# A change to a kernel

A Trainium2 kernel in Tile for eight cores. Each change is traced through the code before it is run; then its result is given, and at the end why.

## The inputs

From the reference program:

~~~python
kernel_name = 'mk_xattn_seq_d1_seqx_r2_07db13'
_drawn_inputs = setup_float32
def setup_float32(seed: int=0):
    np.random.seed(seed)
    _w = jnp.asarray
    def _rec_inputs():
        import jax
        import jax.numpy as jnp
        _rk = jax.random.key(0)
        x = -7.109e-05 + 0.9999 * jax.random.normal(jax.random.fold_in(_rk, 1), (8, 224, 512), jnp.float32)
        _lenS = 224 - jax.random.randint(jax.random.fold_in(_rk, 7), (8,), 0, max(1, 224 // 4) + 1, jnp.int32)
        _lenS2 = 750 - jax.random.randint(jax.random.fold_in(_rk, 8), (8,), 0, max(1, 750 // 4) + 1, jnp.int32)
        _ctx_1024P = jax.random.normal(jax.random.fold_in(_rk, 11), (8, 16, 512), jnp.float32)
        _ctx_1024c = jax.random.dirichlet(jax.random.fold_in(_rk, 511), 0.3 * jnp.ones((16,), jnp.float32), (8, 750))
        _ctx_1024t = jnp.einsum('bsk,bkd->bsd', _ctx_1024c, _ctx_1024P)
        _ctx_1024t = _ctx_1024t * jax.lax.rsqrt(jnp.mean(jnp.square(_ctx_1024t)) + 1e-12) * 0.953939
        ctx_1024 = -5.72187e-05 + 0.999849 * (_ctx_1024t + 0.3 * jax.random.normal(jax.random.fold_in(_rk, 611), (8, 750, 512), jnp.float32))
        return (x, ctx_1024)
    x, ctx_1024 = _rec_inputs()
    def _L0_xattn_setup():
        import jax, jax.numpy as jnp
        import numpy as np
        TOPK = 10
        NUM_HEADS = 16
        key = jax.random.key(0)
        ks = jax.random.split(key, 8)
        B, N, S, D = (32, 1024, 1024, 512)
        sc = 1.0 / np.sqrt(D)
        return {'base_hidden': jax.random.normal(ks[0], (B, N, D), jnp.float32), 'scaffold_hidden': jax.random.normal(ks[1], (B, S, D), jnp.float32), 'in_proj_w': jax.random.normal(ks[2], (3 * D, D), jnp.float32) * sc, 'in_proj_b': jax.random.normal(ks[3], (3 * D,), jnp.float32) * 0.02, 'out_w': jax.random.normal(ks[4], (D, D), jnp.float32) * sc, 'out_b': jax.random.normal(ks[5], (D,), jnp.float32) * 0.02, 'score_w': jax.random.normal(ks[6], (1, D), jnp.float32) * sc, 'score_b': jax.random.normal(ks[7], (1,), jnp.float32) * 0.02}
    _L0_xattn_all = _L0_xattn_setup()
    _L0_xattn_in = {k: v for k, v in _L0_xattn_all.items() if k in ('in_proj_w', 'in_proj_b', 'out_w', 'out_b', 'score_w', 'score_b')}
    del _L0_xattn_all
    return {'x': x, 'ctx_1024': ctx_1024, 'L0_xattn_in_proj_w': _L0_xattn_in['in_proj_w'], 'L0_xattn_in_proj_b': _L0_xattn_in['in_proj_b'], 'L0_xattn_out_w': _L0_xattn_in['out_w'], 'L0_xattn_out_b': _L0_xattn_in['out_b'], 'L0_xattn_score_w': _L0_xattn_in['score_w'], 'L0_xattn_score_b': _L0_xattn_in['score_b']}
def setup_float32(seed=0):
    import zlib
    import numpy as np
    out = dict(_drawn_inputs(seed))
    spreads = {}
    factors = {'L0_xattn_in_proj_b': 8.0, 'L0_xattn_out_b': 8.0}
    for name, (base, spread) in spreads.items():
        noise = np.random.default_rng([zlib.crc32(name.encode()), seed]).standard_normal(out[name].shape)
        drawn = base * np.exp(spread * noise) if base else spread * noise
        out[name] = jnp.asarray(drawn.astype(out[name].dtype))
    for name, factor in factors.items():
        out[name] = (out[name] * factor).astype(out[name].dtype)
    return out
def setup_inputs():
    return {k: jnp.asarray(v).astype(jnp.bfloat16) for k, v in setup_float32(0).items()}
~~~

## The kernel

This version passes the check below.

~~~python
import numpy as np
import concourse.bass as bass
import concourse.tile as tile
from concourse import mybir
BF = mybir.dt.bfloat16
F32 = mybir.dt.float32
I32 = mybir.dt.int32
U32 = mybir.dt.uint32
ALU = mybir.AluOpType
ACTF = mybir.ActivationFunctionType
AX = mybir.AxisListType
B, N, D, S, H, DH, K = 8, 224, 512, 750, 16, 32, 10
NT = 112
KC = [128] * 5 + [110]
def input_shard_spec():
    return {"ctx_1024": (("core_a", "core_b", "hbm"), None, None)}
def kernel(tc, ins, outs):
    nc = tc.nc
    x, ctx = ins["x"], ins["ctx_1024"]
    w_in, b_in = ins["L0_xattn_in_proj_w"], ins["L0_xattn_in_proj_b"]
    w_out, b_out = ins["L0_xattn_out_w"], ins["L0_xattn_out_b"]
    w_sc = ins["L0_xattn_score_w"]
    out = outs[0]
    scale = 1.0 / np.sqrt(np.float32(DH))
    pid = nc.sync.partition_id()
    with tc.sbuf_pool(name="sb", bufs=1) as sb, tc.psum_pool(name="tp", bufs=2) as tp, tc.psum_pool(
        name="mm", bufs=2
    ) as mm, tc.psum_pool(name="lg", bufs=2) as lg:
        x_sb = sb.tile([NT, 2, D], BF, name="x_sb")
        nc.sync.dma_start(
            out=x_sb[:], in_=x[bass.ds(pid, 1), :, :].rearrange("b (t p) d -> p (b t) d", p=NT)
        )
        ws_row = sb.tile([1, D], BF, name="ws_row")
        nc.scalar.dma_start(out=ws_row[:], in_=w_sc[:, :])
        bin_row = sb.tile([1, 3 * D], BF, name="bin_row")
        nc.scalar.dma_start(out=bin_row[:], in_=b_in[:].rearrange("(o d) -> o d", o=1))
        bo_row = sb.tile([1, D], BF, name="bo_row")
        nc.scalar.dma_start(out=bo_row[:], in_=b_out[:].rearrange("(o d) -> o d", o=1))
        wq_sb = sb.tile([128, 4, D], BF, name="wq_sb")
        nc.scalar.dma_start(out=wq_sb[:], in_=w_in[0:D, :].rearrange("(c p) d -> p c d", p=128))
        c_sb = sb.tile([128, 6, D], BF, name="c_sb")
        nc.sync.dma_start(
            out=c_sb[:, 0:5, :], in_=ctx[0, 0:640, :].rearrange("(c p) d -> p c d", p=128)
        )
        nc.sync.dma_start(out=c_sb[:110, 5, :], in_=ctx[0, 640:750, :])
        wk_sb = sb.tile([128, 4, D], BF, name="wk_sb")
        nc.scalar.dma_start(out=wk_sb[:], in_=w_in[D : 2 * D, :].rearrange("(c p) d -> p c d", p=128))
        wv_sb = sb.tile([128, 4, D], BF, name="wv_sb")
        nc.scalar.dma_start(out=wv_sb[:], in_=w_in[2 * D :, :].rearrange("(c p) d -> p c d", p=128))
        wo_sb = sb.tile([128, 4, D], BF, name="wo_sb")
        nc.scalar.dma_start(out=wo_sb[:], in_=w_out[:, :].rearrange("(c p) d -> p c d", p=128))
        outf = out[:, :, :].rearrange("b n d -> (b n) d")
        nc.sync.dma_start(out=outf, in_=x[:, :, :].rearrange("b n d -> (b n) d"))
        ident = sb.tile([128, 128], BF, name="ident")
        nc.gpsimd.memset(ident[:], 0.0)
        nc.gpsimd.affine_select(
            out=ident[:], in_=ident[:], compare_op=ALU.not_equal, fill=1.0, base=0,
            pattern=[[-1, 128]], channel_multiplier=1,
        )
        ones = sb.tile([1, 128], BF, name="ones")
        nc.vector.memset(ones[:], 1.0)
        eye = sb.tile([NT, 2, N], F32, name="eye")
        nc.gpsimd.memset(eye[:], 0.0)
        low = sb.tile([NT, 2, N], F32, name="low")
        nc.gpsimd.memset(low[:], 1.0)
        for t in range(2):
            nc.gpsimd.affine_select(
                out=eye[:, t, :], in_=eye[:, t, :], compare_op=ALU.not_equal, fill=1.0, base=t * NT,
                pattern=[[-1, N]], channel_multiplier=1,
            )
            nc.gpsimd.affine_select(
                out=low[:, t, :], in_=low[:, t, :], compare_op=ALU.is_gt, fill=0.0, base=t * NT,
                pattern=[[-1, N]], channel_multiplier=1,
            )
        iota10 = sb.tile([NT, K], F32, name="iota10")
        nc.gpsimd.iota(iota10[:], pattern=[[1, K]], base=0, channel_multiplier=0,
                       allow_small_or_imprecise_dtypes=True)
        rowid = sb.tile([NT, 2], BF, name="rowid")
        nc.gpsimd.iota(rowid[:], pattern=[[NT, 2]], base=0, channel_multiplier=1,
                       allow_small_or_imprecise_dtypes=True)
        boff_i = sb.tile([80, 1], I32, name="boff_i")
        nc.gpsimd.iota(boff_i[:], pattern=[[0, 1]], base=0, channel_multiplier=1)
        boff = sb.tile([80, 1], F32, name="boff")
        nc.gpsimd.memset(boff[:], 0.0)
        for r in range(1, 8):
            step = sb.tile([80, 1], F32, name=f"step{r}")
            nc.gpsimd.memset(step[:], float(N))
            nc.gpsimd.affine_select(
                out=step[:], in_=step[:], compare_op=ALU.is_ge, fill=0.0, base=-10 * r,
                pattern=[[0, 1]], channel_multiplier=1,
            )
            nc.gpsimd.tensor_add(boff[:], boff[:], step[:])
        hm = sb.tile([128, 4, K], F32, name="hm")
        nc.gpsimd.memset(hm[:], 0.0)
        for j in range(4):
            nc.gpsimd.memset(hm[32 * j : 32 * j + 32, j, :], 1.0)
        def transpose_in(dst, src, nch, rows):
            for k in range(nch):
                r = rows[k]
                ps = tp.tile([128, 4, 128], BF, name="tps")
                for c in range(4):
                    nc.tensor.transpose(ps[:, c, :r], src[:r, k, c * 128 : (c + 1) * 128], ident[:r, :r])
                off = sum(rows[:k])
                eng = nc.vector.tensor_copy if k % 2 == 0 else nc.scalar.copy
                eng(dst[:, :, off : off + r], ps[:, :, :r])
        xT = sb.tile([128, 4, N], BF, name="xT")
        transpose_in(xT, x_sb, 2, [NT, NT])
        wrep = sb.tile([128, 4, 128], BF, name="wrep")
        ps = mm.tile([128, 4, 128], F32, name="mmps")
        for c in range(4):
            nc.tensor.matmul(ps[:, c, :], lhsT=ws_row[:, c * 128 : (c + 1) * 128], rhs=ones[:], start=True, stop=True)
        nc.vector.tensor_copy(wrep[:], ps[:])
        srow = mm.tile([128, N], F32, name="mmps")
        for c in range(4):
            nc.tensor.matmul(srow[:], lhsT=wrep[:, c, :], rhs=xT[:, c, :], start=(c == 0), stop=(c == 3))
        sval = sb.tile([NT, 2], F32, name="sval")
        gt = sb.tile([NT, 2], F32, name="gt")
        eq = sb.tile([NT, 2], F32, name="eq")
        rank = sb.tile([NT, 2], F32, name="rank")
        onehot = sb.tile([NT, 2, K], BF, name="onehot")
        for t in range(2):
            junk = sb.tile([NT, N], F32, name=f"junk{t}")
            nc.vector.scalar_tensor_tensor(
                out=junk[:], in0=srow[:NT, :], scalar=1.0, in1=eye[:, t, :], op0=ALU.mult, op1=ALU.mult,
                accum_out=sval[:, t : t + 1],
            )
            junk2 = sb.tile([NT, N], F32, name=f"junk2{t}")
            nc.vector.tensor_scalar(
                out=junk2[:], in0=srow[:NT, :], scalar1=sval[:, t : t + 1], scalar2=0.0, op0=ALU.is_gt, op1=ALU.add,
                accum_out=gt[:, t : t + 1],
            )
            junk3 = sb.tile([NT, N], F32, name=f"junk3{t}")
            nc.vector.scalar_tensor_tensor(
                out=junk3[:], in0=srow[:NT, :], scalar=sval[:, t : t + 1], in1=low[:, t, :], op0=ALU.is_equal,
                op1=ALU.mult, accum_out=eq[:, t : t + 1],
            )
        nc.vector.tensor_add(rank[:], gt[:], eq[:])
        for t in range(2):
            nc.vector.tensor_scalar(
                out=onehot[:, t, :], in0=iota10[:], scalar1=rank[:, t : t + 1], scalar2=None, op0=ALU.is_equal,
            )
        ips = mm.tile([K, 1], F32, name="mmps")
        for t in range(2):
            nc.tensor.matmul(ips[:], lhsT=onehot[:, t, :], rhs=rowid[:, t : t + 1], start=(t == 0), stop=(t == 1))
        idx_mine = sb.tile([K, 1], F32, name="idx_mine")
        nc.vector.tensor_copy(idx_mine[:], ips[:])
        wqT = sb.tile([128, 4, D], BF, name="wqT")
        transpose_in(wqT, wq_sb, 4, [128] * 4)
        qall = sb.tile([NT, 2, D], BF, name="qall")
        for t in range(2):
            ps = mm.tile([NT, D], F32, name="mmps")
            nc.tensor.matmul(ps[:], lhsT=ones[:, :NT], rhs=bin_row[:, 0:D], start=True, stop=False)
            for c in range(4):
                nc.tensor.matmul(ps[:], lhsT=xT[:, c, t * NT : (t + 1) * NT], rhs=wqT[:, c, :], start=False, stop=(c == 3))
            nc.scalar.copy(qall[:, t, :], ps[:])
        cT = sb.tile([128, 4, S], BF, name="cT")
        transpose_in(cT, c_sb, 6, KC)
        qps = mm.tile([128, 4, K], F32, name="mmps")
        for g in range(4):
            for t in range(2):
                nc.tensor.matmul(qps[:, g, :], lhsT=qall[:, t, g * 128 : (g + 1) * 128], rhs=onehot[:, t, :],
                                 start=(t == 0), stop=(t == 1))
        qbd = sb.tile([128, 4, 4, K], BF, name="qbd")
        for g in range(4):
            nc.vector.tensor_tensor(
                out=qbd[:, g, :, :], in0=qps[:, g, :].unsqueeze(1).to_broadcast([128, 4, K]),
                in1=hm[:], op=ALU.mult,
            )
        qk = sb.tile([128, 4, 160], BF, name="qk")
        for half in range(2):
            ps = mm.tile([128, 2, 160], F32, name="mmps")
            for cc in range(2):
                c = half * 2 + cc
                for g in range(4):
                    nc.tensor.matmul(ps[:, cc, g * 40 : (g + 1) * 40], lhsT=wk_sb[:, g, c * 128 : (c + 1) * 128],
                                     rhs=qbd[:, g, :, :], start=True, stop=True)
            (nc.vector.tensor_copy if half == 0 else nc.scalar.copy)(qk[:, half * 2 : half * 2 + 2, :], ps[:])
        wvT = sb.tile([128, 4, D], BF, name="wvT")
        transpose_in(wvT, wv_sb, 4, [128] * 4)
        woT = sb.tile([128, 4, D], BF, name="woT")
        transpose_in(woT, wo_sb, 4, [128] * 4)
        pT = sb.tile([128, 6, 160], BF, name="pT")
        for h in range(2):
            L = lg.tile([80, 2, 512], F32, name="L")
            Lf = L[:].rearrange("p a b -> p (a b)")
            for (lo, n) in ((0, 512), (512, 238)):
                for c in range(4):
                    nc.tensor.matmul(Lf[:, lo : lo + n], lhsT=qk[:, c, h * 80 : (h + 1) * 80], rhs=cT[:, c, lo : lo + n],
                                     start=(c == 0), stop=(c == 3))
            mx = sb.tile([80, 1], F32, name=f"mx{h}")
            nc.vector.tensor_reduce(out=mx[:], in_=Lf[:, 0:S], axis=AX.X, op=ALU.max)
            nmx = sb.tile([80, 1], F32, name=f"nmx{h}")
            nc.vector.tensor_scalar_mul(nmx[:], mx[:], -float(scale))
            P = sb.tile([80, S], BF, name=f"P{h}")
            den = sb.tile([80, 1], F32, name=f"den{h}")
            nc.scalar.activation(P[:], Lf[:, 0:S], ACTF.Exp, bias=nmx[:], scale=float(scale), accum_out=den[:])
            rden = sb.tile([80, 1], F32, name=f"rden{h}")
            nc.vector.reciprocal(rden[:], den[:])
            dg = sb.tile([80, 80], BF, name=f"dg{h}")
            nc.vector.tensor_scalar(out=dg[:], in0=ident[:80, :80], scalar1=rden[:], scalar2=None, op0=ALU.mult)
            ps = mm.tile([128, 6, 80], F32, name="mmps")
            for k in range(6):
                r = KC[k]
                nc.tensor.matmul(ps[:r, k, :], lhsT=P[:, k * 128 : k * 128 + r], rhs=dg[:], start=True, stop=True)
            nc.vector.tensor_copy(pT[:, 0:5, h * 80 : (h + 1) * 80], ps[:, 0:5, :])
            nc.scalar.copy(pT[:110, 5, h * 80 : (h + 1) * 80], ps[:110, 5, :])
        uT = sb.tile([128, 4, 160], BF, name="uT")
        for half in range(2):
            ps = mm.tile([128, 2, 160], F32, name="mmps")
            for cc in range(2):
                c = half * 2 + cc
                for k in range(6):
                    r = KC[k]
                    nc.tensor.matmul(ps[:, cc, :], lhsT=c_sb[:r, k, c * 128 : (c + 1) * 128], rhs=pT[:r, k, :],
                                     start=(k == 0), stop=(k == 5))
            (nc.vector.tensor_copy if half == 0 else nc.scalar.copy)(uT[:, half * 2 : half * 2 + 2, :], ps[:])
        ops = mm.tile([128, 4, 4, K], F32, name="mmps")
        for g in range(4):
            nc.tensor.matmul(ops[:, g, :, :], lhsT=bin_row[:, 2 * D + g * 128 : 2 * D + (g + 1) * 128], rhs=ones[:, :40],
                             start=True, stop=False)
            for c in range(4):
                nc.tensor.matmul(ops[:, g, :, :], lhsT=wvT[:, c, g * 128 : (g + 1) * 128], rhs=uT[:, c, g * 40 : (g + 1) * 40],
                                 start=False, stop=(c == 3))
        oT = sb.tile([128, 4, K], BF, name="oT")
        for j in range(4):
            nc.vector.tensor_copy(oT[32 * j : 32 * j + 32, :, :], ops[32 * j : 32 * j + 32, :, j, :])
        fps = mm.tile([K, D], F32, name="mmps")
        nc.tensor.matmul(fps[:], lhsT=ones[:, :K], rhs=bo_row[:], start=True, stop=False)
        for c in range(4):
            nc.tensor.matmul(fps[:], lhsT=oT[:, c, :], rhs=woT[:, c, :], start=False, stop=(c == 3))
        mine = sb.tile([K, D], BF, name="mine")
        nc.vector.tensor_copy(mine[:], fps[:])
        idx_all = sb.tile([80, 1], F32, name="idx_all")
        rows_all = sb.tile([80, D], BF, name="rows_all")
        with tc.collective(replica_groups=[list(range(8))], shared_outs=[idx_all[:], rows_all[:]], sems=2) as cc:
            i0 = cc.remote_dma_broadcast_einops(idx_all[:], idx_mine[:], remote_sem=cc.sems[0], repeat="R q f -> S (R q) f")
            i1 = cc.remote_dma_broadcast_einops(rows_all[:], mine[:], remote_sem=cc.sems[1], repeat="R q f -> S (R q) f")
            cc.wait_inc(cc.sems[0], i0, acquire=[idx_all[:]])
            cc.wait_inc(cc.sems[1], i1, acquire=[rows_all[:]])
        idx_i = sb.tile([80, 1], U32, name="idx_i")
        nc.vector.tensor_tensor(out=idx_i[:], in0=idx_all[:], in1=boff[:], op=ALU.add)
        nc.gpsimd.indirect_dma_start(
            out=outf, out_offset=bass.IndirectOffsetOnAxis(ap=idx_i[:, :1], axis=0),
            in_=rows_all[:], in_offset=None,
        )
~~~

## The check

Each version is built for the chip and then run in the instruction-level simulator with its race detector on. The run must end, and the outputs must be finite and agree with the reference within bounds. A version can fail by a data race, a semaphore race, a deadlock, NaN or inf, wrong values, a read of memory that it has not written, or a refusal by the build. The simulator fills memory that was never written with NaN and refuses most reads of bytes that still belong to an earlier tile. Tile gives a tile its slot at its first write; tiles of one tag take their slots in the order in which the code first writes them, while other ready work may be reordered; a deadlock over slots is found when the kernel is built.

## Change 1, to the kernel above

~~~diff
--- before.py
+++ after.py
@@ -4,16 +4,19 @@
 from concourse import mybir
 BF = mybir.dt.bfloat16
 F32 = mybir.dt.float32
-I32 = mybir.dt.int32
 U32 = mybir.dt.uint32
 ALU = mybir.AluOpType
 ACTF = mybir.ActivationFunctionType
 AX = mybir.AxisListType
+ET = mybir.EngineType
 B, N, D, S, H, DH, K = 8, 224, 512, 750, 16, 32, 10
 NT = 112
 KC = [128] * 5 + [110]
+KOFF = [128 * i for i in range(6)]
+SA = 384
 def input_shard_spec():
-    return {"ctx_1024": (("core_a", "core_b", "hbm"), None, None)}
+    eight = ("core_a", "core_b", "hbm")
+    return {"ctx_1024": (eight, None, None), "L0_xattn_out_w": (("core_a", "core_b"), "hbm")}
 def kernel(tc, ins, outs):
     nc = tc.nc
     x, ctx = ins["x"], ins["ctx_1024"]
@@ -21,225 +24,262 @@
     w_out, b_out = ins["L0_xattn_out_w"], ins["L0_xattn_out_b"]
     w_sc = ins["L0_xattn_score_w"]
     out = outs[0]
-    scale = 1.0 / np.sqrt(np.float32(DH))
-    pid = nc.sync.partition_id()
-    with tc.sbuf_pool(name="sb", bufs=1) as sb, tc.psum_pool(name="tp", bufs=2) as tp, tc.psum_pool(
-        name="mm", bufs=2
-    ) as mm, tc.psum_pool(name="lg", bufs=2) as lg:
+    outf = out[:, :, :].rearrange("b n d -> (b n) d")
+    scale = float(1.0 / np.sqrt(np.float32(DH)))
+    v, a, pe, gp, sp = nc.vector, nc.scalar, nc.tensor, nc.gpsimd, nc.sync
+    with tc.sbuf_pool(name="sb", bufs=1) as sb, tc.psum_pool(name="lg", bufs=2) as lg, tc.psum_pool(
+        name="tp", bufs=2
+    ) as tp, tc.psum_pool(name="mm", bufs=2) as mm, tc.manual_schedule(
+        engines={ET.PE, ET.DVE, ET.Activation, ET.SP, ET.Pool}
+    ):
         x_sb = sb.tile([NT, 2, D], BF, name="x_sb")
-        nc.sync.dma_start(
-            out=x_sb[:], in_=x[bass.ds(pid, 1), :, :].rearrange("b (t p) d -> p (b t) d", p=NT)
-        )
+        wq_sb = sb.tile([128, 4, D], BF, name="wq_sb")
+        wk_sb = sb.tile([128, 4, D], BF, name="wk_sb")
+        wv_sb = sb.tile([128, 256], BF, name="wv_sb")
+        wo_sb = sb.tile([128, 256], BF, name="wo_sb")
+        c_sb = sb.tile([128, 6, D], BF, name="c_sb")
         ws_row = sb.tile([1, D], BF, name="ws_row")
-        nc.scalar.dma_start(out=ws_row[:], in_=w_sc[:, :])
         bin_row = sb.tile([1, 3 * D], BF, name="bin_row")
-        nc.scalar.dma_start(out=bin_row[:], in_=b_in[:].rearrange("(o d) -> o d", o=1))
         bo_row = sb.tile([1, D], BF, name="bo_row")
-        nc.scalar.dma_start(out=bo_row[:], in_=b_out[:].rearrange("(o d) -> o d", o=1))
-        wq_sb = sb.tile([128, 4, D], BF, name="wq_sb")
-        nc.scalar.dma_start(out=wq_sb[:], in_=w_in[0:D, :].rearrange("(c p) d -> p c d", p=128))
-        c_sb = sb.tile([128, 6, D], BF, name="c_sb")
-        nc.sync.dma_start(
-            out=c_sb[:, 0:5, :], in_=ctx[0, 0:640, :].rearrange("(c p) d -> p c d", p=128)
-        )
-        nc.sync.dma_start(out=c_sb[:110, 5, :], in_=ctx[0, 640:750, :])
-        wk_sb = sb.tile([128, 4, D], BF, name="wk_sb")
-        nc.scalar.dma_start(out=wk_sb[:], in_=w_in[D : 2 * D, :].rearrange("(c p) d -> p c d", p=128))
-        wv_sb = sb.tile([128, 4, D], BF, name="wv_sb")
-        nc.scalar.dma_start(out=wv_sb[:], in_=w_in[2 * D :, :].rearrange("(c p) d -> p c d", p=128))
-        wo_sb = sb.tile([128, 4, D], BF, name="wo_sb")
-        nc.scalar.dma_start(out=wo_sb[:], in_=w_out[:, :].rearrange("(c p) d -> p c d", p=128))
-        outf = out[:, :, :].rearrange("b n d -> (b n) d")
-        nc.sync.dma_start(out=outf, in_=x[:, :, :].rearrange("b n d -> (b n) d"))
+        pid_a = a.partition_id()
+        wq_d = w_in[0:D, :].rearrange("(c p) d -> p c d", p=128)
+        wk_d = w_in[D : 2 * D, :].rearrange("(c p) d -> p c d", p=128)
+        c_d = ctx[0, 0:640, :].rearrange("(c p) d -> p c d", p=128)
+        sp.dma_start(out=wq_sb[:, 0:2, :], in_=wq_d[:, 0:2, :])
+        sp.dma_start(out=wq_sb[:, 2:3, :], in_=wq_d[:, 2:3, :])
+        a.dma_start(out=x_sb[:], in_=x[bass.ds(pid_a, 1), :, :].rearrange("b (t p) d -> p (b t) d", p=NT))
+        a.dma_start(out=wv_sb[:], in_=w_in[bass.ds((pid_a // 2) * 128 + 2 * D, 128), bass.ds((pid_a % 2) * 256, 256)])
+        sp.dma_start(out=wq_sb[:, 3:4, :], in_=wq_d[:, 3:4, :])
+        sp.dma_start(out=wo_sb[:], in_=w_out[:, :])
+        sp.dma_start(out=c_sb[:, 0:2, :], in_=c_d[:, 0:2, :])
+        sp.dma_start(out=c_sb[:, 2:5, :], in_=c_d[:, 2:5, :])
+        sp.dma_start(out=wk_sb[:], in_=wk_d)
+        sp.dma_start(out=c_sb[:110, 5, :], in_=ctx[0, 640:750, :])
+        pid_s = sp.partition_id()
+        sp.dma_start(out=nc.ap_or_oob(outf, pid_s == 0), in_=x[:, :, :].rearrange("b n d -> (b n) d"))
+        zt = sb.tile([128, 512], BF, name="zt")
+        v.memset(zt[:], 0.0)
         ident = sb.tile([128, 128], BF, name="ident")
-        nc.gpsimd.memset(ident[:], 0.0)
-        nc.gpsimd.affine_select(
-            out=ident[:], in_=ident[:], compare_op=ALU.not_equal, fill=1.0, base=0,
-            pattern=[[-1, 128]], channel_multiplier=1,
-        )
+        v.memset(ident[:], 0.0)
         ones = sb.tile([1, 128], BF, name="ones")
-        nc.vector.memset(ones[:], 1.0)
-        eye = sb.tile([NT, 2, N], F32, name="eye")
-        nc.gpsimd.memset(eye[:], 0.0)
-        low = sb.tile([NT, 2, N], F32, name="low")
-        nc.gpsimd.memset(low[:], 1.0)
-        for t in range(2):
-            nc.gpsimd.affine_select(
-                out=eye[:, t, :], in_=eye[:, t, :], compare_op=ALU.not_equal, fill=1.0, base=t * NT,
-                pattern=[[-1, N]], channel_multiplier=1,
-            )
-            nc.gpsimd.affine_select(
-                out=low[:, t, :], in_=low[:, t, :], compare_op=ALU.is_gt, fill=0.0, base=t * NT,
-                pattern=[[-1, N]], channel_multiplier=1,
-            )
+        v.memset(ones[:], 1.0)
+        onesb = sb.tile([128, 128], BF, name="onesb")
+        v.memset(onesb[:], 1.0)
+        thr = sb.tile([NT, 2, N], F32, name="thr")
+        v.memset(thr[:], -1e-37)
+        seg = sb.tile([80, 7], F32, name="seg")
+        v.memset(seg[:], float(N))
+        hm = sb.tile([128, 4, K], F32, name="hm")
+        v.memset(hm[:], 0.0)
+        for j in range(4):
+            v.memset(hm[32 * j : 32 * j + 32, j, :], scale)
+        gp.affine_select(out=ident[:], in_=ident[:], compare_op=ALU.not_equal, fill=1.0, base=0,
+                         pattern=[[-1, 128]], channel_multiplier=1)
+        gp.dma_start(out=ws_row[:], in_=w_sc[:, :])
+        gp.dma_start(out=bin_row[:], in_=b_in[:].rearrange("(o d) -> o d", o=1))
+        for t in range(2):
+            gp.affine_select(out=thr[:, t, :], in_=thr[:, t, :], compare_op=ALU.is_gt, fill=0.0, base=t * NT,
+                             pattern=[[-1, N]], channel_multiplier=1)
         iota10 = sb.tile([NT, K], F32, name="iota10")
-        nc.gpsimd.iota(iota10[:], pattern=[[1, K]], base=0, channel_multiplier=0,
-                       allow_small_or_imprecise_dtypes=True)
+        gp.iota(iota10[:], pattern=[[1, K]], base=0, channel_multiplier=0, allow_small_or_imprecise_dtypes=True)
         rowid = sb.tile([NT, 2], BF, name="rowid")
-        nc.gpsimd.iota(rowid[:], pattern=[[NT, 2]], base=0, channel_multiplier=1,
-                       allow_small_or_imprecise_dtypes=True)
-        boff_i = sb.tile([80, 1], I32, name="boff_i")
-        nc.gpsimd.iota(boff_i[:], pattern=[[0, 1]], base=0, channel_multiplier=1)
-        boff = sb.tile([80, 1], F32, name="boff")
-        nc.gpsimd.memset(boff[:], 0.0)
-        for r in range(1, 8):
-            step = sb.tile([80, 1], F32, name=f"step{r}")
-            nc.gpsimd.memset(step[:], float(N))
-            nc.gpsimd.affine_select(
-                out=step[:], in_=step[:], compare_op=ALU.is_ge, fill=0.0, base=-10 * r,
-                pattern=[[0, 1]], channel_multiplier=1,
-            )
-            nc.gpsimd.tensor_add(boff[:], boff[:], step[:])
-        hm = sb.tile([128, 4, K], F32, name="hm")
-        nc.gpsimd.memset(hm[:], 0.0)
-        for j in range(4):
-            nc.gpsimd.memset(hm[32 * j : 32 * j + 32, j, :], 1.0)
-        def transpose_in(dst, src, nch, rows):
-            for k in range(nch):
-                r = rows[k]
-                ps = tp.tile([128, 4, 128], BF, name="tps")
-                for c in range(4):
-                    nc.tensor.transpose(ps[:, c, :r], src[:r, k, c * 128 : (c + 1) * 128], ident[:r, :r])
-                off = sum(rows[:k])
-                eng = nc.vector.tensor_copy if k % 2 == 0 else nc.scalar.copy
-                eng(dst[:, :, off : off + r], ps[:, :, :r])
+        gp.iota(rowid[:], pattern=[[NT, 2]], base=0, channel_multiplier=1, allow_small_or_imprecise_dtypes=True)
+        gp.dma_start(out=bo_row[:], in_=b_out[:].rearrange("(o d) -> o d", o=1))
+        gp.affine_select(out=seg[:], in_=seg[:], compare_op=ALU.is_ge, fill=0.0, base=-10,
+                         pattern=[[-10, 7]], channel_multiplier=1)
+        warm = lg.tile([128, 512], F32, name="warm", tag="L")
+        def dummy(n, width=512):
+            for _ in range(n):
+                pe.matmul(warm[:, :width], lhsT=zt[:, 0:128], rhs=zt[:, :width], start=True, stop=True)
+        def t_group(src, k, r, pool=None, tag="tps"):
+            ps = (pool or tp).tile([128, 4, 128], BF, name="tps", tag=tag)
+            for c in range(4):
+                pe.transpose(ps[:, c, :r], src[:r, k, c * 128 : (c + 1) * 128], ident[:r, :r])
+            return ps
+        vcopy, acopy = v.tensor_copy, a.copy
+        wqT = sb.tile([128, 4, D], BF, name="wqT")
         xT = sb.tile([128, 4, N], BF, name="xT")
-        transpose_in(xT, x_sb, 2, [NT, NT])
+        cT = sb.tile([128, 4, S], BF, name="cT")
+        dummy(3)
+        ps0 = t_group(wq_sb, 0, 128)
+        acopy(wqT[:, :, 0:128], ps0[:])
+        ps1 = t_group(wq_sb, 1, 128)
+        acopy(wqT[:, :, 128:256], ps1[:])
         wrep = sb.tile([128, 4, 128], BF, name="wrep")
-        ps = mm.tile([128, 4, 128], F32, name="mmps")
+        wps = mm.tile([128, 4, 128], F32, name="mmps", tag="mm")
         for c in range(4):
-            nc.tensor.matmul(ps[:, c, :], lhsT=ws_row[:, c * 128 : (c + 1) * 128], rhs=ones[:], start=True, stop=True)
-        nc.vector.tensor_copy(wrep[:], ps[:])
-        srow = mm.tile([128, N], F32, name="mmps")
+            pe.matmul(wps[:, c, :], lhsT=ws_row[:, c * 128 : (c + 1) * 128], rhs=ones[:], start=True, stop=True)
+        vcopy(wrep[:], wps[:])
+        ps = t_group(wq_sb, 2, 128)
+        acopy(wqT[:, :, 256:384], ps[:])
+        px0 = t_group(x_sb, 0, NT, lg, "L")
+        px1 = t_group(x_sb, 1, NT)
+        vcopy(xT[:, :, 0:NT], px0[:, :, :NT])
+        acopy(xT[:, :, NT:N], px1[:, :, :NT])
+        ps = t_group(wq_sb, 3, 128)
+        srow = mm.tile([NT, N], F32, name="srow", tag="mm")
         for c in range(4):
-            nc.tensor.matmul(srow[:], lhsT=wrep[:, c, :], rhs=xT[:, c, :], start=(c == 0), stop=(c == 3))
+            pe.matmul(srow[:], lhsT=wrep[:, c, :NT], rhs=xT[:, c, :], start=(c == 0), stop=(c == 3))
+        acopy(wqT[:, :, 384:512], ps[:])
         sval = sb.tile([NT, 2], F32, name="sval")
-        gt = sb.tile([NT, 2], F32, name="gt")
-        eq = sb.tile([NT, 2], F32, name="eq")
         rank = sb.tile([NT, 2], F32, name="rank")
         onehot = sb.tile([NT, 2, K], BF, name="onehot")
         for t in range(2):
-            junk = sb.tile([NT, N], F32, name=f"junk{t}")
-            nc.vector.scalar_tensor_tensor(
-                out=junk[:], in0=srow[:NT, :], scalar=1.0, in1=eye[:, t, :], op0=ALU.mult, op1=ALU.mult,
-                accum_out=sval[:, t : t + 1],
-            )
-            junk2 = sb.tile([NT, N], F32, name=f"junk2{t}")
-            nc.vector.tensor_scalar(
-                out=junk2[:], in0=srow[:NT, :], scalar1=sval[:, t : t + 1], scalar2=0.0, op0=ALU.is_gt, op1=ALU.add,
-                accum_out=gt[:, t : t + 1],
-            )
-            junk3 = sb.tile([NT, N], F32, name=f"junk3{t}")
-            nc.vector.scalar_tensor_tensor(
-                out=junk3[:], in0=srow[:NT, :], scalar=sval[:, t : t + 1], in1=low[:, t, :], op0=ALU.is_equal,
-                op1=ALU.mult, accum_out=eq[:, t : t + 1],
-            )
-        nc.vector.tensor_add(rank[:], gt[:], eq[:])
-        for t in range(2):
-            nc.vector.tensor_scalar(
-                out=onehot[:, t, :], in0=iota10[:], scalar1=rank[:, t : t + 1], scalar2=None, op0=ALU.is_equal,
-            )
-        ips = mm.tile([K, 1], F32, name="mmps")
-        for t in range(2):
-            nc.tensor.matmul(ips[:], lhsT=onehot[:, t, :], rhs=rowid[:, t : t + 1], start=(t == 0), stop=(t == 1))
+            junk = sb.tile([NT, NT], F32, name=f"junk{t}")
+            v.scalar_tensor_tensor(out=junk[:], in0=srow[:, t * NT : (t + 1) * NT], scalar=1.0, in1=ident[:NT, :NT],
+                                   op0=ALU.mult, op1=ALU.mult, accum_out=sval[:, t : t + 1])
+        for t in range(2):
+            junk = sb.tile([NT, N], F32, name=f"junkb{t}")
+            v.scalar_tensor_tensor(out=junk[:], in0=srow[:], scalar=sval[:, t : t + 1], in1=thr[:, t, :],
+                                   op0=ALU.subtract, op1=ALU.is_gt, accum_out=rank[:, t : t + 1])
+        for t in range(2):
+            v.tensor_scalar(out=onehot[:, t, :], in0=iota10[:], scalar1=rank[:, t : t + 1], scalar2=None,
+                            op0=ALU.is_equal)
+        wvo = sb.tile([128, 2, 2, 128], BF, name="wvo")
+        ps = tp.tile([128, 2, 2, 128], BF, name="tps", tag="tps")
+        for i, src in enumerate((wv_sb, wo_sb)):
+            for c in range(2):
+                pe.transpose(ps[:, i, c, :], src[:, c * 128 : (c + 1) * 128], ident[:])
+        acopy(wvo[:], ps[:])
+        def c_group(k, eng, pool=None, tag="tps"):
+            r = KC[k]
+            ps = t_group(c_sb, k, r, pool, tag)
+            eng(cT[:, :, KOFF[k] : KOFF[k] + r], ps[:, :, :r])
+        c_group(0, acopy)
+        c_group(1, acopy)
+        dummy(2)
+        xs_ps = mm.tile([128, 4, K], F32, name="xs_ps", tag="mm")
+        for c in range(4):
+            for t in range(2):
+                pe.matmul(xs_ps[:, c, :], lhsT=x_sb[:, t, c * 128 : (c + 1) * 128], rhs=onehot[:, t, :],
+                          start=(t == 0), stop=(t == 1))
+        xsT = sb.tile([128, 4, K], BF, name="xsT")
+        vcopy(xsT[:], xs_ps[:])
+        ips = mm.tile([K, 1], F32, name="ips", tag="mm")
+        for t in range(2):
+            pe.matmul(ips[:], lhsT=onehot[:, t, :], rhs=rowid[:, t : t + 1], start=(t == 0), stop=(t == 1))
         idx_mine = sb.tile([K, 1], F32, name="idx_mine")
-        nc.vector.tensor_copy(idx_mine[:], ips[:])
-        wqT = sb.tile([128, 4, D], BF, name="wqT")
-        transpose_in(wqT, wq_sb, 4, [128] * 4)
-        qall = sb.tile([NT, 2, D], BF, name="qall")
-        for t in range(2):
-            ps = mm.tile([NT, D], F32, name="mmps")
-            nc.tensor.matmul(ps[:], lhsT=ones[:, :NT], rhs=bin_row[:, 0:D], start=True, stop=False)
+        vcopy(idx_mine[:], ips[:])
+        qps = mm.tile([128, 4, K], F32, name="qps", tag="mm")
+        for g in range(4):
+            pe.matmul(qps[:, g, :], lhsT=bin_row[:, g * 128 : (g + 1) * 128], rhs=ones[:, :K], start=True, stop=False)
             for c in range(4):
-                nc.tensor.matmul(ps[:], lhsT=xT[:, c, t * NT : (t + 1) * NT], rhs=wqT[:, c, :], start=False, stop=(c == 3))
-            nc.scalar.copy(qall[:, t, :], ps[:])
-        cT = sb.tile([128, 4, S], BF, name="cT")
-        transpose_in(cT, c_sb, 6, KC)
-        qps = mm.tile([128, 4, K], F32, name="mmps")
-        for g in range(4):
-            for t in range(2):
-                nc.tensor.matmul(qps[:, g, :], lhsT=qall[:, t, g * 128 : (g + 1) * 128], rhs=onehot[:, t, :],
-                                 start=(t == 0), stop=(t == 1))
+                pe.matmul(qps[:, g, :], lhsT=wqT[:, c, g * 128 : (g + 1) * 128], rhs=xsT[:, c, :],
+                          start=False, stop=(c == 3))
         qbd = sb.tile([128, 4, 4, K], BF, name="qbd")
-        for g in range(4):
-            nc.vector.tensor_tensor(
-                out=qbd[:, g, :, :], in0=qps[:, g, :].unsqueeze(1).to_broadcast([128, 4, K]),
-                in1=hm[:], op=ALU.mult,
-            )
+        v.tensor_tensor(out=qbd[:], in0=qps[:].unsqueeze(2).to_broadcast([128, 4, 4, K]),
+                        in1=hm[:].unsqueeze(1).to_broadcast([128, 4, 4, K]), op=ALU.mult)
+        c_group(2, acopy)
+        c_group(3, vcopy)
+        c_group(4, acopy)
         qk = sb.tile([128, 4, 160], BF, name="qk")
-        for half in range(2):
-            ps = mm.tile([128, 2, 160], F32, name="mmps")
-            for cc in range(2):
-                c = half * 2 + cc
-                for g in range(4):
-                    nc.tensor.matmul(ps[:, cc, g * 40 : (g + 1) * 40], lhsT=wk_sb[:, g, c * 128 : (c + 1) * 128],
-                                     rhs=qbd[:, g, :, :], start=True, stop=True)
-            (nc.vector.tensor_copy if half == 0 else nc.scalar.copy)(qk[:, half * 2 : half * 2 + 2, :], ps[:])
-        wvT = sb.tile([128, 4, D], BF, name="wvT")
-        transpose_in(wvT, wv_sb, 4, [128] * 4)
-        woT = sb.tile([128, 4, D], BF, name="woT")
-        transpose_in(woT, wo_sb, 4, [128] * 4)
-        pT = sb.tile([128, 6, 160], BF, name="pT")
+        for hf in range(2):
+            kps = mm.tile([128, 4, 80], F32, name="kps", tag="mm")
+            for c in range(4):
+                for gg in range(2):
+                    g = 2 * hf + gg
+                    pe.matmul(kps[:, c, gg * 40 : gg * 40 + 40], lhsT=wk_sb[:, g, c * 128 : (c + 1) * 128],
+                              rhs=qbd[:, g, :, :], start=True, stop=True)
+            (vcopy if hf == 0 else acopy)(qk[:, :, hf * 80 : hf * 80 + 80], kps[:])
+        c_group(5, vcopy)
+        P = [sb.tile([80, S], BF, name=f"P{h}") for h in range(2)]
+        den2 = [sb.tile([80, 2], F32, name=f"den2{h}") for h in range(2)]
+        pieces = ((0, SA), (SA, S - SA))
         for h in range(2):
-            L = lg.tile([80, 2, 512], F32, name="L")
-            Lf = L[:].rearrange("p a b -> p (a b)")
-            for (lo, n) in ((0, 512), (512, 238)):
+            L = lg.tile([80, 2, 512], F32, name="L", tag="L")
+            m2 = sb.tile([80, 2], F32, name=f"m2{h}")
+            nmx = sb.tile([80, 1], F32, name=f"nmx{h}")
+            for i, (lo, n) in enumerate(pieces):
                 for c in range(4):
-                    nc.tensor.matmul(Lf[:, lo : lo + n], lhsT=qk[:, c, h * 80 : (h + 1) * 80], rhs=cT[:, c, lo : lo + n],
-                                     start=(c == 0), stop=(c == 3))
-            mx = sb.tile([80, 1], F32, name=f"mx{h}")
-            nc.vector.tensor_reduce(out=mx[:], in_=Lf[:, 0:S], axis=AX.X, op=ALU.max)
-            nmx = sb.tile([80, 1], F32, name=f"nmx{h}")
-            nc.vector.tensor_scalar_mul(nmx[:], mx[:], -float(scale))
-            P = sb.tile([80, S], BF, name=f"P{h}")
-            den = sb.tile([80, 1], F32, name=f"den{h}")
-            nc.scalar.activation(P[:], Lf[:, 0:S], ACTF.Exp, bias=nmx[:], scale=float(scale), accum_out=den[:])
-            rden = sb.tile([80, 1], F32, name=f"rden{h}")
-            nc.vector.reciprocal(rden[:], den[:])
-            dg = sb.tile([80, 80], BF, name=f"dg{h}")
-            nc.vector.tensor_scalar(out=dg[:], in0=ident[:80, :80], scalar1=rden[:], scalar2=None, op0=ALU.mult)
-            ps = mm.tile([128, 6, 80], F32, name="mmps")
-            for k in range(6):
-                r = KC[k]
-                nc.tensor.matmul(ps[:r, k, :], lhsT=P[:, k * 128 : k * 128 + r], rhs=dg[:], start=True, stop=True)
-            nc.vector.tensor_copy(pT[:, 0:5, h * 80 : (h + 1) * 80], ps[:, 0:5, :])
-            nc.scalar.copy(pT[:110, 5, h * 80 : (h + 1) * 80], ps[:110, 5, :])
-        uT = sb.tile([128, 4, 160], BF, name="uT")
-        for half in range(2):
-            ps = mm.tile([128, 2, 160], F32, name="mmps")
-            for cc in range(2):
-                c = half * 2 + cc
-                for k in range(6):
-                    r = KC[k]
-                    nc.tensor.matmul(ps[:, cc, :], lhsT=c_sb[:r, k, c * 128 : (c + 1) * 128], rhs=pT[:r, k, :],
-                                     start=(k == 0), stop=(k == 5))
-            (nc.vector.tensor_copy if half == 0 else nc.scalar.copy)(uT[:, half * 2 : half * 2 + 2, :], ps[:])
-        ops = mm.tile([128, 4, 4, K], F32, name="mmps")
-        for g in range(4):
-            nc.tensor.matmul(ops[:, g, :, :], lhsT=bin_row[:, 2 * D + g * 128 : 2 * D + (g + 1) * 128], rhs=ones[:, :40],
-                             start=True, stop=False)
-            for c in range(4):
-                nc.tensor.matmul(ops[:, g, :, :], lhsT=wvT[:, c, g * 128 : (g + 1) * 128], rhs=uT[:, c, g * 40 : (g + 1) * 40],
-                                 start=False, stop=(c == 3))
-        oT = sb.tile([128, 4, K], BF, name="oT")
-        for j in range(4):
-            nc.vector.tensor_copy(oT[32 * j : 32 * j + 32, :, :], ops[32 * j : 32 * j + 32, :, j, :])
-        fps = mm.tile([K, D], F32, name="mmps")
-        nc.tensor.matmul(fps[:], lhsT=ones[:, :K], rhs=bo_row[:], start=True, stop=False)
-        for c in range(4):
-            nc.tensor.matmul(fps[:], lhsT=oT[:, c, :], rhs=woT[:, c, :], start=False, stop=(c == 3))
-        mine = sb.tile([K, D], BF, name="mine")
-        nc.vector.tensor_copy(mine[:], fps[:])
+                    pe.matmul(L[:, i, :n], lhsT=qk[:, c, h * 80 : (h + 1) * 80], rhs=cT[:, c, lo : lo + n],
+                              start=(c == 0), stop=(c == 3))
+                v.tensor_reduce(out=m2[:, i : i + 1], in_=L[:, i, :n], axis=AX.X, op=ALU.max)
+            v.tensor_reduce(out=nmx[:], in_=m2[:], axis=AX.X, op=ALU.max, negate=True)
+            for i, (lo, n) in enumerate(pieces):
+                a.activation(P[h][:, lo : lo + n], L[:, i, :n], ACTF.Exp, bias=nmx[:], scale=1.0,
+                             accum_out=den2[h][:, i : i + 1])
         idx_all = sb.tile([80, 1], F32, name="idx_all")
         rows_all = sb.tile([80, D], BF, name="rows_all")
-        with tc.collective(replica_groups=[list(range(8))], shared_outs=[idx_all[:], rows_all[:]], sems=2) as cc:
-            i0 = cc.remote_dma_broadcast_einops(idx_all[:], idx_mine[:], remote_sem=cc.sems[0], repeat="R q f -> S (R q) f")
-            i1 = cc.remote_dma_broadcast_einops(rows_all[:], mine[:], remote_sem=cc.sems[1], repeat="R q f -> S (R q) f")
+        w2T = sb.tile([128, 8, 2, 2, 128], BF, name="w2T")
+        mine = sb.tile([K, D], BF, name="mine")
+        with tc.collective(replica_groups=[list(range(8))], shared_outs=[idx_all[:], rows_all[:], w2T[:]],
+                           sems=3) as cc:
+            i0 = cc.remote_dma_broadcast_einops(idx_all[:], idx_mine[:], remote_sem=cc.sems[0],
+                                                repeat="R q f -> S (R q) f")
+            i1 = cc.remote_dma_broadcast_einops(w2T[:], wvo[:], remote_sem=cc.sems[1],
+                                                repeat="R p i c f -> S p R i c f")
             cc.wait_inc(cc.sems[0], i0, acquire=[idx_all[:]])
-            cc.wait_inc(cc.sems[1], i1, acquire=[rows_all[:]])
-        idx_i = sb.tile([80, 1], U32, name="idx_i")
-        nc.vector.tensor_tensor(out=idx_i[:], in0=idx_all[:], in1=boff[:], op=ALU.add)
-        nc.gpsimd.indirect_dma_start(
-            out=outf, out_offset=bass.IndirectOffsetOnAxis(ap=idx_i[:, :1], axis=0),
-            in_=rows_all[:], in_offset=None,
-        )
+            cc.wait_inc(cc.sems[1], i1, acquire=[w2T[:]])
+            boff = sb.tile([80, 1], F32, name="boff")
+            idx_i = sb.tile([80, 1], U32, name="idx_i")
+            uT = sb.tile([128, 4, 160], BF, name="uT")
+            ops = None
+            for h in range(2):
+                den = sb.tile([80, 1], F32, name=f"den{h}")
+                rden = sb.tile([80, 1], F32, name=f"rden{h}")
+                dg = sb.tile([80, 80], BF, name=f"dg{h}")
+                rB = sb.tile([128, 80], F32, name=f"rB{h}")
+                pT = sb.tile([128, 6, 80], BF, name=f"pT{h}")
+                for i in range(2):
+                    pps = tp.tile([128, 3, 80], BF, name="tps", tag="tps")
+                    for kk in range(3):
+                        k = 3 * i + kk
+                        r = KC[k]
+                        pe.transpose(pps[:r, kk, :], P[h][:, KOFF[k] : KOFF[k] + r], ident[:80, :80])
+                    if i == 0:
+                        vcopy(pT[:, 0:3, :], pps[:])
+                    else:
+                        vcopy(pT[:, 3:5, :], pps[:, 0:2, :])
+                        vcopy(pT[:110, 5, :], pps[:110, 2, :])
+                v.tensor_reduce(out=den[:], in_=den2[h][:], axis=AX.X, op=ALU.add)
+                v.reciprocal(rden[:], den[:])
+                v.tensor_scalar(out=dg[:], in0=ident[:80, :80], scalar1=rden[:], scalar2=None, op0=ALU.mult)
+                rps = tp.tile([128, 80], F32, name="rps", tag="tps")
+                pe.matmul(rps[:], lhsT=onesb[:80, :], rhs=dg[:], start=True, stop=True)
+                acopy(rB[:], rps[:])
+                if h == 0:
+                    ups = mm.tile([128, 4, 80], F32, name="ups", tag="mm")
+                    for c in range(4):
+                        for k in range(6):
+                            r = KC[k]
+                            pe.matmul(ups[:, c, :], lhsT=c_sb[:r, k, c * 128 : (c + 1) * 128], rhs=pT[:r, k, :],
+                                      start=(k == 0), stop=(k == 5))
+                    v.tensor_tensor(out=uT[:, :, 0:80], in0=ups[:], in1=rB[:].unsqueeze(1).to_broadcast([128, 4, 80]),
+                                    op=ALU.mult)
+                else:
+                    u2 = [lg.tile([128, 2, 512], F32, name="u2", tag="L") for _ in range(2)]
+                    for i in range(2):
+                        for c in range(4):
+                            for k in range(3 * i, 3 * i + 3):
+                                r = KC[k]
+                                pe.matmul(u2[c // 2][:, c % 2, 0:80], lhsT=c_sb[:r, k, c * 128 : (c + 1) * 128],
+                                          rhs=pT[:r, k, :], start=(k == 0), stop=(k == 5))
+                    for c in range(4):
+                        v.tensor_tensor(out=uT[:, c, 80:160], in0=u2[c // 2][:, c % 2, 0:80], in1=rB[:], op=ALU.mult)
+                ops = mm.tile([128, 2, 4, K], F32, name="ops", tag="mm")
+                for gg in range(2):
+                    g = 2 * h + gg
+                    pe.matmul(ops[:, gg, :, :], lhsT=bin_row[:, 2 * D + g * 128 : 2 * D + (g + 1) * 128],
+                              rhs=ones[:, :40], start=True, stop=False)
+                    for c in range(4):
+                        pe.matmul(ops[:, gg, :, :], lhsT=w2T[:, 2 * g + c // 2, 0, c % 2, :],
+                                  rhs=uT[:, c, g * 40 : (g + 1) * 40], start=False, stop=(c == 3))
+                oT = sb.tile([128, 2, K], BF, name=f"oT{h}")
+                for j in range(4):
+                    (vcopy if j % 2 == 0 else acopy)(oT[32 * j : 32 * j + 32, :, :], ops[32 * j : 32 * j + 32, :, j, :])
+                if h == 0:
+                    fps = tp.tile([K, 4, 128], F32, name="fps", tag="tps")
+                    pe.matmul(fps[:].rearrange("p a b -> p (a b)"), lhsT=ones[:, :K], rhs=bo_row[:], start=True, stop=False)
+                for gg in range(2):
+                    g = 2 * h + gg
+                    pe.matmul(fps[:], lhsT=oT[:, gg, :], rhs=w2T[:, bass.ds(g // 2, 4, step=2), 1, g % 2, :], start=False, stop=(g == 3))
+            fl = fps[:].rearrange("p a b -> p (a b)")
+            vcopy(mine[:, 0:256], fl[:, 0:256])
+            acopy(mine[:, 256:512], fl[:, 256:512])
+            v.tensor_reduce(out=boff[:], in_=seg[:], axis=AX.X, op=ALU.add)
+            v.tensor_tensor(out=idx_i[:], in0=idx_all[:], in1=boff[:], op=ALU.add)
+            i3 = cc.remote_dma_broadcast_einops(rows_all[:], mine[:], remote_sem=cc.sems[2],
+                                                repeat="R q f -> S (R q) f")
+            cc.wait_inc(cc.sems[2], i3, acquire=[rows_all[:]])
+        gp.indirect_dma_start(out=outf, out_offset=bass.IndirectOffsetOnAxis(ap=idx_i[:, :1], axis=0),
+                              in_=rows_all[:], in_offset=None)
~~~

### Trace

1. The diff, in order.
   - Constants: `ET`, `KOFF`, `SA = 384`; `I32` goes. `input_shard_spec` now also cuts out_w 4 ways by rows and 2 ways by columns.
   - Pools: lg/tp/mm keep two buffers each; a `manual_schedule` over five engines is added.
   - Loads: wv and wo become [128, 256] per core; DMAs are spread over SP, ACT and Pool; the x→out copy targets `nc.ap_or_oob(outf, pid_s == 0)`.
   - Constants on chip: zt, onesb, thr and seg are new; hm now carries `scale`.
   - Front: `warm` under tag L, transposes, wrep, srow, a new ranking, xs_ps/xsT, qps, qbd, kps.
   - Attention: L split 384/366, unnormalised P, rB, ups/u2, ops per half, fps under tag tps.
   - One collective with three semaphores: idx_all, w2T, rows_all. The scatter stays.

2. PSUM banks. Tag tps is at most [K,4,128] F32 = 2048 B, so 2 banks; tag mm is 2 banks. The total is 8 of 8.

3. Could the fixed engine orders and the slots form a cycle? Tag L is first written as warm, px0, L0, L1, u2[0], u2[1]. `dummy(2)` writes warm again after px0 exists, which needs no third slot. L0 takes px0's slot after `vcopy(xT[:, :, 0:NT], ...)`, and L1 takes warm's. u2[0] needs L0's Exp reads and u2[1] needs L1's; both stand earlier on ACT, before any ACT work that depends on u2. No cycle arises.

4. Tag tps: wq0, wq1, wq2, x1, wq3, wvo, c0 to c5, and for h=0 pps, pps, rps, fps. wq3 needs wq2's ACT copy, which precedes the ACT copy of x1. fps lives from h=0 to the end, leaving one slot for pps0, pps1 and rps of h=1. pps1 needs the vcopy of pps0, and rps needs the two vcopies of pps1. DVE performs those before dg, and PE issues in the same order, so one free slot suffices: the slots come from a free pool.

5. Tag mm: wps, srow, xs_ps, ips, qps, kps0, kps1, ups, ops0, ops1. ips takes srow's slot or xs_ps's; DVE's rank reads of srow precede onehot, which xs_ps needs anyway. ops1 needs ups or ops0, both copied in h=0. This closes.

6. Accumulation groups. In u2 the loop leaves c=0 open after k=2 while c=1 starts. Does that start clear c=0's bits? `u2[c // 2][:, c % 2, 0:80]` steps 512 F32, a whole 2 KiB bank, so each c owns a bank; the Trainium skill's PSUM page says a start clears bits over the bank holding the output only. In ups the four groups share a bank, but each finishes k=0..5 before the next starts. fps stays open across ops1, pps and rps, which lie in other banks. The first fps matmul covers all 512 columns.

7. Same-bank reads by two engines: `vcopy(mine[:, 0:256], ...)` beside `acopy(mine[:, 256:512], ...)`, both on fps. The Trainium skill's PSUM page states that a ScalarE read against a VectorE read of one bank and quadrant collides. Tile serialises any two-engine pair on one bank within a tensor, and both views derive from fps. The oT copies read different 32-partition quadrants.

8. Ranking. `srow - sval > thr`: affine_select keeps -1e-37 where p + 112t - j > 0, otherwise 0. For j < i a tie gives 0 > -1e-37, counted; for j >= i only greater scores count. This equals gt + eq. sval is the diagonal of the 112-column slice against ident, with zeros added. The accumulator of this instruction sums, as eq required before. onehot is therefore unchanged.

9. q path. xs_ps picks x columns by onehot exactly; qps adds bin_row and Wq. hm's scale moves 1/sqrt(32) into qbd, and Exp uses scale 1.0 with nmx = -max over both pieces. qk columns: hf*80 + gg*40 = g*40, as before. qbd is written whole before kps; wk_sb arrives by its own DMA.

10. Sharded weights. Core R loads Wv rows 128(R//2), columns 256(R%2). After transpose and broadcast, w2T[p,R,0,c,f] = Wv[128(R//2)+f, 128(2(R%2)+c)+p]. The read `2 * g + c // 2, 0, c % 2` gives row block g and column block c: first g=0,c=0 → R=0; middle g=1,c=2 → R=3,c=0; last g=3,c=3 → R=7,c=1. For out_w, `ds(g // 2, 4, step=2)` at g=3 gives R=1,3,5,7 with c=1, thus column block 3 and row blocks 0..3. Both agree, with the hbm axis as the low bit of the core id, as in the ctx order.

11. Unwritten bytes. c_sb chunk 5 is read only on 110 partitions; pps index 2 of i=1 is copied on 110; pT is read with r=110. KOFF[5]+110 = 750. L pieces 384 and 366 match what matmuls write. seg sums to 224*floor(p/10). `den2` receives both accumulators. rB[p,q] is the sum over k of dg[k,q] = rden[q].

12. Legality. Transposes write BF from BF, even counts (112, 110, 80, 128). Every DVE op takes at most one PSUM tensor. Pool touches SBUF only. qbd's three free dimensions fit.

13. Collective. Can a core wait before its peers send? i0 and i1 are both issued before their waits, and i3 depends on w2T and idx_all, which each core sends without needing a peer's rows. Each transfer has its own semaphore. The readers of w2T, idx_all and rows_all follow the `acquire` lists.

14. The x→out copy. On cores 1 to 7 the destination is out of bounds, so only core 0's out receives all 1792 rows; the others receive only their 80 scattered rows. Does the check read those outputs? out has no shard and every core previously formed the same full copy. Which copy is compared is not printed. On core 0 the scatter follows the copy through the same outf tensor, and all 80 rows are present, so that copy is complete.

15. Weighing. Slots, banks, indices and semaphores close. The riskiest access is the guarded write in step 14; for core 0 it is closed by `pid_s == 0` and the ordering on outf, while the other copies rest on an unprinted choice. No printed line yields a certain fault, so the forecast is that the version passes, with NaN in the other cores' outputs as the main alternative.

Verdict before the run: it passes the check (chance of passing: 70 in 100).

### Result

The version read memory that it had not written, or went out of bounds.

~~~text
concourse.bass_interp.WorkerFailure: Worker process crashed during simulation: 2 (exit code 1), 3 (exit code 1), 4 (exit code 1), 5 (exit code 1), 6 (exit code 1), 7 (exit code 1), 8 (exit code 1)
Worker 2 raised concourse.bass_interp.OOBError: RegAP byte_offset=4294967294 out of bounds for memref out with byte size max_offset=1835008
(The other workers' errors are in this exception's `raised`, and on stderr.)
~~~

## Trying a fix

Worker 2's message reports a byte offset of 4294967294, which is 2^32 - 2, against `out`, whose size is 8*224*512*2 = 1835008 bytes. Workers 2 to 8 crashed, likely cores 1 to 7. The added destination `nc.ap_or_oob(outf, pid_s == 0)` gives those cores a deliberately invalid address, and the plain `sp.dma_start` does not skip it: the access is refused. Step 14 noticed the invalid destination but took it for a silent skip. A repair has to supply a valid destination on every core. Skipping the copy under a branch would end the error but leave every other core's `out` with only 80 scattered rows. Since the passing version copied on each core, the guard itself is the fault. No other printed DMA uses `ap_or_oob`.

~~~diff
--- before.py
+++ after.py
@@ -56,6 +56,5 @@
         sp.dma_start(out=wk_sb[:], in_=wk_d)
         sp.dma_start(out=c_sb[:110, 5, :], in_=ctx[0, 640:750, :])
-        pid_s = sp.partition_id()
-        sp.dma_start(out=nc.ap_or_oob(outf, pid_s == 0), in_=x[:, :, :].rearrange("b n d -> (b n) d"))
+        sp.dma_start(out=outf, in_=x[:, :, :].rearrange("b n d -> (b n) d"))
         zt = sb.tile([128, 512], BF, name="zt")
         v.memset(zt[:], 0.0)
~~~

Every core again writes all 1792 rows of `out` at a valid offset, and its scatter on Pool stays ordered after that copy through `outf`. No tile, bank or semaphore is added. The crash may have hidden a later fault in the sharded weights, the reused PSUM slots or the three-semaphore collective, but the recounts in steps 2 to 13 give none. The remaining doubt is such a hidden fault, so passing is likely. Chance of passing: 84 in 100.

The patched version passed the check.

The run confirms that the guarded destination caused the crash and that no further fault hid behind it in the simulator; the patched version was not run on a chip. The patch cures the fault but gives up the copy on core 0 alone. "A repair has to supply a valid destination on every core" is too strong: a core that issues no copy needs none. The run does not show whether the check reads the other cores' copies.

## Why change 1 failed

The deciding rule comes from the message: the simulator raises an error on this plain DMA's out-of-range address and does not skip the transfer. Before the change the destination was plain `outf`, valid on all eight cores.

Whether a chip would drop the transfer or abort is not settled: the Trainium skill's hang page names an invalid address, followed by an abort, as the likely cause of a DMA that never completes.

The trace in hindsight. Step 14 stood on the right line and accepted it: "On cores 1 to 7 the destination is out of bounds, so only core 0's out receives all 1792 rows". It assumed a silent skip and turned to which core's output is compared. Nothing under "The check" exempts such an access, though its list does not name one, and no printed line tells the DMA to ignore such an address. Step 15 named NaN in other outputs as the main alternative; the run ended on the address instead, and the patched version, which copies on all cores, leaves that question open.

Step 12 never examined the guarded operand as a new one. Step 5's "ips takes srow's slot or xs_ps's" was left undecided, harmlessly: the patched version passed. Step 13 is wrong that `i3` depends on `idx_all`: it sends `mine`, which is computed with `w2T` and never reads `idx_all`. It also treats `cc.wait_inc` as a point where a core waits, whereas that call only declares a coming count and later accesses to the acquired buffers wait for it. Neither slip bears on this fault.

To carry over. When a change makes a plain DMA conditional by sending its address out of bounds, take the cores where the predicate is false and ask what makes that access legal there; without a line or rule that skips it, count it as an out-of-bounds access.
